# A change to a kernel

A Trainium2 kernel in raw Bass. Each change is traced through the code before it is run; then its result is given, and at the end why.

## The kernel

This version passes the check below. Parts that the changes do not touch are left out, as marked.

~~~python
from contextlib import ExitStack
import concourse.bass as bass
from concourse import mybir
F32 = mybir.dt.float32
BF16 = mybir.dt.bfloat16
I32 = mybir.dt.int32
I8 = mybir.dt.int8
ALU = mybir.AluOpType
ACT = mybir.ActivationFunctionType
AX = mybir.AxisListType
P = 128
HEADS = 8
LN_EPS = 1e-5
LEAK = 0.2
MASKED = -9.0e15
CODE_LO, CODE_HI = -1.0, 4.0
# ... lines 17 to 19 left out
        self.B, self.N, self.D = x.shape
        self.C = self.N // P
        self.F = ff
        self.FC = ff // P
# ... lines 24 to 26 left out
def settle(eng, w):
    eng.sem_inc(w["settled"], 1)
def prepare(nc, z, w, io, keep):
    with ExitStack() as ctx:
        def sb(name, shape, dt=F32):
            return ctx.enter_context(nc.sbuf_tensor(name, shape, dt))
        def sem(name):
            return keep.enter_context(nc.semaphore(name))
        D, R = z.D, z.R
# ... lines 36 to 47 left out
        ps = ctx.enter_context(nc.psum_tensor("prep_ps", [P, 4, 512], F32))
# ... lines 49 to 52 left out
        mult = sem("prep_mult")
# ... lines 54 to 79 left out
        def _(sp):
            for dst, src in loads[0::2]:
                sp.dma_start(dst, src).then_inc(loaded, 16)
# ... lines 83 to 93 left out
        def _(act):
# ... lines 95 to 98 left out
            act.copy(raw1_t[:, :], ps[:, 0, 0:D]).then_inc(copied, 1)
            act.copy(raw2_t[:, :], ps[:, 1, 0:D]).then_inc(copied, 1)
            act.copy(right[:, 0:D], raw2[:, :]).then_inc(copied, 1)
            act.wait_ge(mult, 1)
            act.copy(right[:, D:D + 2], ps[:, 2, 0:2]).then_inc(copied, 1)
            act.wait_ge(mult, 2)
            act.copy(w["wcat"][:, :], ps[:, 3, 0:D + 4]).then_inc(done, 1)
        @block.tensor
        def _(pe):
# ... lines 108 to 112 left out
            pe.matmul(ps[:, 2, 0:2], raw2_t[:, :], a2[:, :], start=True, stop=True).then_inc(mult, 1)
            pe.wait_ge(copied, 4)
            pe.matmul(ps[:, 3, 0:D + 4], raw1_t[:, :], right[:, :], start=True, stop=True).then_inc(mult, 1)
        @block.vector
        def _(dve):
# ... lines 118 to 136 left out
            then(dve.scalar_tensor_tensor(out=acc[:, :], in0=part[:, :], scalar=e[0:3, 1:2], in1=acc[:, :],
                                          op0=ALU.mult, op1=ALU.add))
            then(dve.scalar_tensor_tensor(out=acc[:, :], in0=part2[:, :], scalar=e[0:3, 2:3], in1=acc[:, :],
                                          op0=ALU.mult, op1=ALU.add))
            then(dve.tensor_copy(w["bias3"][:, :], acc[:, :]))
def graph_layer(nc, z, w, io, xs, codes, spread, keep):
    with ExitStack() as ctx:
        def sb(name, shape, dt=F32):
            return ctx.enter_context(nc.sbuf_tensor("a_" + name, shape, dt))
        def ps(name, shape, dt=F32):
            return ctx.enter_context(nc.psum_tensor("a_" + name, shape, dt))
        def sem(name):
            return keep.enter_context(nc.semaphore("a_" + name))
        B, N, D, C, FC = z.B, z.N, z.D, z.C, z.FC
        adj_in = sb("adj_in", [P, C, N], I32)
# ... lines 152 to 164 stand in the diff
        total = [sb(f"total{k}", [P, C]) for k in range(2)]
        inv = [sb(f"inv{k}", [P, C]) for k in range(2)]
        y = [sb(f"y{k}", [P, C, D]) for k in range(2)]
        stats = [sb(f"stats{k}", [P, C, 6]) for k in range(2)]
        mv = [sb(f"mv{k}", [P, C, 2]) for k in range(2)]
        lnv = [sb(f"lnv{k}", [P, C]) for k in range(2)]
        rstd = [sb(f"rstd{k}", [P, C]) for k in range(2)]
        shift = [sb(f"shift{k}", [P, C]) for k in range(2)]
        h = sb("h", [P, C, D])
        h_t = sb("h_t", [P, N])
        hid = sb("hid", [P, FC, N])
        sq_dump = sb("sq_dump", [P, C, N], BF16)
        pair = ps("pair", [P, 2, 512])
        turn = ps("turn", [P, 512])
        row = [ps(f"row{k}", [P, 512]) for k in range(2)]
        out = ps("out", [P, 512])
        mid = [ps(f"mid{k}", [P, 512]) for k in range(2)]
        code_ps = pair[:, :, :].rearrange("p a n -> p (a n)").bitcast(BF16).rearrange("p (c n) -> p c n", c=C)
        adj_loaded, x_loaded, xs_loaded = sem("adj_loaded"), sem("x_loaded"), sem("xs_loaded")
        code_ready = sem("code_ready")
# ... lines 185 to 191 stand in the diff
        negated = [sem(f"negated{k}") for k in range(2)]
        max_ready = [sem(f"max_ready{k}") for k in range(2)]
        leak_ready = [sem(f"leak_ready{k}") for k in range(2)]
        score_ready = [sem(f"score_ready{k}") for k in range(2)]
        exp_ready = [sem(f"exp_ready{k}") for k in range(2)]
        inv_ready = [sem(f"inv_ready{k}") for k in range(2)]
        scaled = [sem(f"scaled{k}") for k in range(2)]
        hw_done, hw_ready = sem("hw_done"), sem("hw_ready")
        round2_done = sem("round2_done")
        summed = [sem(f"summed{k}") for k in range(2)]
# ... lines 202 to 205 left out
        shift_ready = [sem(f"shift_ready{k}") for k in range(2)]
        centred = [sem(f"centred{k}") for k in range(2)]
        gained = [sem(f"gained{k}") for k in range(2)]
        norm_ready = [sem(f"norm_ready{k}") for k in range(2)]
        h_turned, h_t_ready = sem("h_turned"), sem("h_t_ready")
        mid_done, hid_ready = sem("mid_done"), sem("hid_ready")
# ... lines 212 to 242 stand in the diff
            def turn_h(b):
                pe.wait_ge(norm_ready[0], b + 1)
                pe.wait_ge(summed[1], b)
                for c in range(C):
                    mm = pe.transpose(out[:, c * P:(c + 1) * P], h[:, c, :], ident[:, :])
# ... lines 248 to 254 stand in the diff
                mm.then_inc(code_turned, 1)
            def x_weights(b):
                pe.wait_ge(x_t_ready, b + 1)
                pe.wait_ge(codes_kept, b + 1)
                for c in range(C):
                    at = (c % 2) * (D + 4)
                    mm = pe.matmul(pair[:, c // 2, at:at + D + 4], x_t[:, c * P:(c + 1) * P], w["wcat"][:, :],
                                   start=True, stop=True)
# ... lines 263 to 270 stand in the diff
                pe.wait_ge(masked[k], C * b)
                for c in range(C):
                    mm = pe.transpose(row[k][:, c * P:(c + 1) * P], s1[c].to_broadcast([P, P]), ident[:, :])
                mm.then_inc(row_ready[k], 1)
            def feed_up(b, f):
                if f == 0:
                    pe.wait_ge(h_t_ready, b + 1)
                if f >= 2 or not (isinstance(b, int) and b == 0):
                    pe.wait_ge(hid_ready, FC * b + f - 1)
                pe.matmul(mid[f % 2][:, :], w["wff1"][0][:, f * P:(f + 1) * P], h_t[:, :],
                          start=True, stop=True).then_inc(mid_done, 1)
            def feed_down(b):
                pe.wait_ge(hid_ready, FC * b + FC)
                for c in range(C):
                    pe.matmul(out[:, c * D:(c + 1) * D], w["ones3"][:, :], w["bias3"][:, 0:D], start=True, stop=False)
                    for f in range(FC):
                        mm = pe.matmul(out[:, c * D:(c + 1) * D], hid[:, f, c * P:(c + 1) * P], w["wff2"][0][:, f, :],
                                       start=False, stop=(f == FC - 1))
                mm.then_inc(ff_done, 1)
            def round_two(b):
                pe.wait_ge(exp_ready[1], C * b + C)
                pe.wait_ge(scaled[1], b + 1)
                for ic in range(C):
                    for jc in range(C):
                        mm = pe.matmul(turn[:, ic * D:(ic + 1) * D], att[1][:, jc, ic * P:(ic + 1) * P], hw_n[:, jc, :],
                                       start=(jc == 0), stop=(jc == C - 1))
                mm.then_inc(round2_done, 1)
            def round_one(b):
                pe.wait_ge(exp_ready[0], C * b + C)
                pe.wait_ge(scaled[0], b + 1)
                for ic in range(C):
                    at = (ic % 2) * (D + 2)
                    for jc in range(C):
# ... lines 304 to 377 stand in the diff
                act.activation(hid[:, f, :], mid[f % 2][:, :], ACT.Relu, bias=w["bff1"][0][:, f:f + 1]).then_inc(hid_ready, 1)
            def exps(k, b):
                act.wait_ge(max_ready[k], b + 1)
                act.wait_ge(inv_ready[k], b)
                for c in range(C):
                    act.wait_ge(score_ready[k], C * b + c + 1)
                    act.activation(att[k][:, c, :], att[k][:, c, :], ACT.Exp, bias=neg_max[k][:, c:c + 1],
                                   accum_out=total[k][:, c:c + 1]).then_inc(exp_ready[k], 1)
            def rstds(k, b):
                act.wait_ge(mv_ready[k], C * b + C)
                act.activation(lnv[k][:, :], mv[k][:, :, 1], ACT.Ln, bias=w["eps"][:, :]).then_inc(ln_done[k], 1)
                act.wait_ge(ln_done[k], b + 1)
                act.wait_ge(shift_ready[k], b)
                act.wait_ge(centred[k], C * b)
                act.activation(rstd[k][:, :], lnv[k][:, :], ACT.Exp, scale=-0.5).then_inc(rstd_ready[k], 1)
# ... lines 393 to 403 stand in the diff
                settle(dve, w)
# ... lines 405 to 420 stand in the diff
                dve.wait_ge(inv_ready[k], b + 1)
                dve.wait_ge(free, b)
                for c in range(C):
                    mm = dve.tensor_scalar(dst[:, c, :], src[:, c, 0:dst.shape[2]], inv[k][:, c:c + 1], None, ALU.mult)
                mm.then_inc(scaled[k], 1)
            def norm_stats(k, b):
                dve.wait_ge(summed[k], b + 1)
                for c in range(C):
                    dve.bn_stats(stats[k][:, c, :], y[k][:, c, :]).then_inc(stats_ready[k], 1)
                dve.wait_ge(shift_ready[k], b)
                dve.wait_ge(ln_done[k], b)
                dve.wait_ge(stats_ready[k], C * b + C)
                settle(dve, w)
                for c in range(C):
                    dve.bn_aggr(mv[k][:, c, :], stats[k][:, c, :]).then_inc(mv_ready[k], 1)
            def norm_shift(k, b):
                dve.wait_ge(rstd_ready[k], b + 1)
# ... lines 438 to 501 stand in the diff
                if free is not None:
                    pool.wait_ge(free, value)
                    pool.wait_ge(summed[1], value)
                settle(pool, w)
                pool.tensor_tensor(dst, y[k][:, :, :], gain, ALU.mult).then_inc(gained[k], 1)
# ... lines 507 to 537 stand in the diff
            return ctx.enter_context(nc.sbuf_tensor("b_" + name, shape, dt))
        def ps(name, shape, dt=F32):
            return ctx.enter_context(nc.psum_tensor("b_" + name, shape, dt))
        B, N, D, C, H, DH, R = z.B, z.N, z.D, z.C, HEADS, z.DH, z.R
        G, GH = 2, HEADS // 2
        S = G * C
# ... lines 544 to 547 left out
        q_stack = [sb(f"q_stack{k}", [K + 2, H, N], BF16) for k in range(2)]
        k_stack = [sb(f"k_stack{k}", [K + 2, H, N], BF16) for k in range(2)]
        x_own = sb("x_own", [P, C, D])
        x_t = sb("x_t", [P, N])
        parts = [sb(f"parts{k}", [P, 3, N], BF16) for k in range(2)]
        rest = [sb(f"rest{k}", [P, N]) for k in range(2)]
# ... lines 554 to 569 left out
        rstd = sb("rstd", [P, C])
        shift = sb("shift", [P, C])
# ... lines 572 to 584 left out
        def sem(name):
            if name not in made:
                made[name] = keep.enter_context(nc.semaphore("b_" + name))
            return made[name]
# ... lines 589 to 601 left out
        def reads_before(path, b, name):
# ... lines 603 to 608 left out
            first, each = count(2, 99), count(3, 99) - count(2, 99)
# ... lines 610 to 618 left out
        def past(eng, sem, value):
            if not isinstance(value, int) or value > 0:
                eng.wait_ge(sem, value)
        def moved(b, par, s, by):
            return b + (s + by) // S, (par + (s + by) // S) % 2, (s + by) % S
        def at_most(value, bound):
            return min(value, bound) if isinstance(value, int) else value
        def both_paths(eng, run):
            eng.wait_ge(flagged, 1)
            flag = eng.value_load(general[0:1, 0:1], min_val=0, max_val=1)
            with eng.If(flag):
                run(1, [float(r) for r in range(1, R)] + [None])
            with eng.Else():
                run(0, [1.0])
        block = ctx.enter_context(nc.Block())
        @block.sync
        def _(sp):
# ... lines 636 to 641 stand in the diff
                        stack = (q_stack, k_stack)[n][par]
                        if n == 0:
                            moves = [(0, T, src.rearrange("t d h i -> (t d) h i")),
                                     (T, T + 2 * DH, src[0:2].rearrange("t d h i -> (t d) h i")),
                                     (T + 2 * DH, K, src[0])]
                        else:
                            moves = [(0, T, src[0:1].to_broadcast([3, DH, H, N])),
                                     (T, T + 2 * DH, src[1:2].to_broadcast([2, DH, H, N])),
                                     (T + 2 * DH, K, src[2])]
                        for lo, hi, at in moves:
                            sp.dma_start(stack[lo:hi, :, :], at).then_inc(sem("stacked"), 16)
                def load_tops(t, b, par, g):
                    sp.wait_ge(sem("misc_read"), reads_before(path, t, f"top{g}") + 1)
                    for n in range(2):
                        dst = q_stack[par][K + n:K + n + 1, GH * g:GH * (g + 1), :].rearrange("o h i -> o (h i)")
# ... lines 657 to 662 stand in the diff
                                     parts[n][:, t, :]).then_inc(sem(f"parts_out{n}"), 16)
                def turn(b, par):
                    if live(b + 1):
# ... lines 666 to 674 left out
                turns(sp, turn)
                for n in range(2):
                    sp.wait_ge(sem(f"parts_out{n}"), 48 * B)
            both_paths(sp, run)
        @block.tensor
        def _(pe):
# ... lines 681 to 683 left out
            def run(path, rels):
# ... lines 685 to 696 left out
                def scores(b, par, s, u):
                    if not live(b):
                        return
                    g, c = s // C, s % C
                    if c == 0 and u == 0:
                        pe.wait_ge(sem(f"tops_in{g}"), 32 * (b + 1))
                    past(pe, sem("exp_ready"), 2 * (S * b + s) + u - 1)
                    for k in range(2):
                        h = GH * g + 2 * u + k
                        mm = pe.matmul(score[u][:, k, :], k_stack[par][:, h, c * P:(c + 1) * P], q_stack[par][:, h, :],
                                       start=True, stop=True)
                    mm.then_inc(sem(f"score_ready{u}"), 1)
# ... lines 709 to 768 left out
                def turn(b, par):
# ... lines 770 to 788 left out
        def _(act):
            def run(path, rels):
                NR = len(rels)
                def exps(b, s, u):
                    if not live(b):
                        return
                    if u == 0:
                        past(act, sem("picked_used"), NR * (S * b + s - 1))
                    act.wait_ge(sem(f"score_ready{u}"), S * b + s + 1)
                    act.activation(prob[s % 2][:, 2 * u:2 * u + 2, :], score[u][:, :, :], ACT.Exp,
                                   scale=float(DH) ** -0.5).then_inc(sem("exp_ready"), 1)
# ... lines 800 to 814 left out
                def item(t, par, name, by):
# ... lines 816 to 826 left out
                    elif name in ("q", "k"):
                        n = "qk".index(name)
                        act.wait_ge(sem(f"parts_out{n}"), 48 * b)
                        act.activation(parts[n][:, 0, :], misc[:, :], ACT.Identity,
                                       bias=w["b" + name][:, :]).then_inc(sem(f"part0_ready{n}"), 1)
# ... lines 832 to 853 left out
                        act.wait_ge(sem("gained"), b)
# ... lines 855 to 860 left out
                def rstds(b):
                    if live(b):
                        act.wait_ge(sem("mv_ready"), C * b + C)
                        act.activation(lnv[:, :], mv[:, :, 1], ACT.Ln, bias=w["eps"][:, :]).then_inc(sem("ln_done"), 1)
                        act.wait_ge(sem("ln_done"), b + 1)
                        act.wait_ge(sem("centred"), C * b)
                        act.activation(rstd[:, :], lnv[:, :], ACT.Exp, scale=-0.5).then_inc(sem("rstd_ready"), 1)
                def turn(b, par):
# ... lines 869 to 889 left out
        def _(dve):
# ... lines 891 to 896 left out
            def run(path, rels):
# ... lines 898 to 971 left out
                        dve.wait_ge(sem("gained"), b)
# ... lines 973 to 977 left out
                        dve.wait_ge(sem("shift_ready"), b)
# ... lines 979 to 985 left out
                        dve.wait_ge(sem("centred"), C * b)
                        dve.scalar_tensor_tensor(out=shift[:, :], in0=mv[:, :, 0], scalar=-1.0, in1=rstd[:, :],
                                                 op0=ALU.mult, op1=ALU.mult).then_inc(sem("shift_ready"), 1)
                def turn(b, par):
# ... lines 990 to 1013 left out
        def _(pool):
# ... lines 1015 to 1022 left out
            def run(path, rels):
                NR = len(rels)
                def pick(b, par, s):
# ... lines 1026 to 1028 left out
                    for rel in range(NR):
# ... lines 1030 to 1032 left out
                        for hh in range(POOL_HEADS):
                            pool.wait_ge(sem("exp_ready"), 2 * (S * b + s) + hh // 2 + 1)
                            pool.tensor_tensor(picked[(NR * s + rel) % 2][:, hh, :], prob[s % 2][:, hh, :], m[:, s % C, :],
                                               ALU.mult).then_inc(sem("picked_pool"), 1)
# ... lines 1037 to 1041 left out
                def norm_apply(b):
                    if not live(b):
                        return
                    pool.wait_ge(sem("shift_ready"), b + 1)
                    settle(pool, w)
                    for c in range(C):
                        pool.tensor_scalar(y[:, c, :], y[:, c, :], rstd[:, c:c + 1], shift[:, c:c + 1],
                                           ALU.mult, ALU.add).then_inc(sem("centred"), 1)
                    pool.wait_ge(sem("centred"), C * b + C)
                    settle(pool, w)
                    gain = w["ln"][:, 4, :].unsqueeze(1).to_broadcast([P, C, D])
                    bias = w["ln"][:, 5, :].unsqueeze(1).to_broadcast([P, C, D])
                    pool.tensor_tensor(xs[:, b, :, :], y[:, :, :], gain, ALU.mult).then_inc(sem("gained"), 1)
                    pool.wait_ge(sem("gained"), b + 1)
                    settle(pool, w)
                    pool.tensor_tensor(xs[:, b, :, :], xs[:, b, :, :], bias, ALU.add).then_inc(sem("normed"), 1)
                def turn(b, par):
# ... lines 1059 to 1066 left out
def feed_forward(nc, z, w, xs, out, keep):
    with ExitStack() as ctx:
        def sb(name, shape, dt=F32):
            return ctx.enter_context(nc.sbuf_tensor("c_" + name, shape, dt))
        def ps(name, shape, dt=F32):
            return ctx.enter_context(nc.psum_tensor("c_" + name, shape, dt))
        def sem(name):
            return keep.enter_context(nc.semaphore("c_" + name))
        B, N, D, C, FC = z.B, z.N, z.D, z.C, z.FC
# ... lines 1076 to 1083 left out
        rstd = sb("rstd", [P, C])
        shift = sb("shift", [P, C])
        turn = ps("turn", [P, 512])
        mid = [ps(f"mid{k}", [P, 512]) for k in range(FC)]
        down = ps("down", [P, 512])
        own, turned, x_t_ready = sem("own"), sem("turned"), sem("x_t_ready")
        mid_done = [sem(f"mid_done{f}") for f in range(FC)]
        hid_ready = [sem(f"hid_ready{f}") for f in range(FC)]
        down_done, summed, stats_ready, mv_ready = sem("down_done"), sem("summed"), sem("stats_ready"), sem("mv_ready")
        ln_done, rstd_ready, shift_ready = sem("ln_done"), sem("rstd_ready"), sem("shift_ready")
        centred, gained, normed, stored = sem("centred"), sem("gained"), sem("normed"), sem("stored")
# ... lines 1095 to 1101 stand in the diff
        def _(sp):
            def step(t, first, second):
                if second:
                    sp.wait_ge(normed, t)
                    settle(sp, w)
                    sp.dma_start(out[t - 1, :, :].rearrange("(p c) d -> p c d", c=C), res[:, :, :]).then_inc(stored, 16)
            steps(sp, step)
            sp.wait_ge(stored, 16 * B)
        @block.tensor
        def _(pe):
            def step(t, first, second):
                if first:
# ... lines 1114 to 1118 left out
                if second:
                    pe.wait_ge(summed, t - 1)
                    pe.wait_ge(hid_ready[FC - 1], t)
# ... lines 1122 to 1128 left out
                if first:
                    pe.wait_ge(x_t_ready, t + 1)
                    for f in range(FC):
                        pe.wait_ge(hid_ready[f], t)
                        pe.matmul(mid[f][:, :], w["wff1"][1][:, f * P:(f + 1) * P], x_t[:, :],
                                  start=True, stop=True).then_inc(mid_done[f], 1)
            steps(pe, step)
        @block.scalar
        def _(act):
            def step(t, first, second):
                if first:
                    act.wait_ge(turned, t)
                    act.copy(x_own[:, :, :], xs[:, t, :, :]).then_inc(own, 1)
                    act.wait_ge(turned, t + 1)
                    act.wait_ge(mid_done[FC - 1], t)
                    act.copy(x_t[:, :], turn[:, :]).then_inc(x_t_ready, 1)
                if first:
                    act.wait_ge(down_done, t)
                    for f in range(FC):
                        act.wait_ge(mid_done[f], t + 1)
                        act.activation(hid[:, f, :], mid[f][:, :], ACT.Gelu, bias=w["bff1"][1][:, f:f + 1]).then_inc(hid_ready[f], 1)
                if second:
                    act.wait_ge(mv_ready, C * t)
                    act.activation(lnv[:, :], mv[:, :, 1], ACT.Ln, bias=w["eps"][:, :]).then_inc(ln_done, 1)
                    act.wait_ge(ln_done, t)
                    act.wait_ge(centred, C * (t - 1))
                    act.activation(rstd[:, :], lnv[:, :], ACT.Exp, scale=-0.5).then_inc(rstd_ready, 1)
            steps(act, step)
        @block.vector
        def _(dve):
            def step(t, first, second):
                if second:
                    b = t - 1
                    dve.wait_ge(down_done, t)
                    dve.wait_ge(gained, b)
                    dve.tensor_tensor(y[:, :, :], down[:, :].rearrange("p (c d) -> p c d", c=C), xs[:, b, :, :],
                                      ALU.add).then_inc(summed, 1)
                    dve.wait_ge(summed, t)
                    for c in range(C):
                        dve.bn_stats(stats[:, c, :], y[:, c, :]).then_inc(stats_ready, 1)
                    dve.wait_ge(shift_ready, b)
# ... lines 1170 to 1174 left out
                    dve.wait_ge(centred, C * b)
                    dve.scalar_tensor_tensor(out=shift[:, :], in0=mv[:, :, 0], scalar=-1.0, in1=rstd[:, :],
                                             op0=ALU.mult, op1=ALU.mult).then_inc(shift_ready, 1)
            steps(dve, step)
        @block.gpsimd
        def _(pool):
            def step(t, first, second):
                if second:
                    b = t - 1
                    pool.wait_ge(shift_ready, t)
                    settle(pool, w)
                    for c in range(C):
                        pool.tensor_scalar(y[:, c, :], y[:, c, :], rstd[:, c:c + 1], shift[:, c:c + 1],
                                           ALU.mult, ALU.add).then_inc(centred, 1)
                    pool.wait_ge(centred, C * t)
                    gain = w["ln"][:, 6, :].unsqueeze(1).to_broadcast([P, C, D])
                    bias = w["ln"][:, 7, :].unsqueeze(1).to_broadcast([P, C, D])
                    pool.wait_ge(stored, 16 * b)
                    pool.tensor_tensor(res[:, :, :], y[:, :, :], gain, ALU.mult).then_inc(gained, 1)
                    pool.wait_ge(gained, t)
                    pool.tensor_tensor(res[:, :, :], res[:, :, :], bias, ALU.add).then_inc(normed, 1)
# ... lines 1196 to 1200 left out
def build(nc, io, out, upto=9):
    z = Sizes(io["x"], io["L0_gnn_w_ff1"].shape[1], io["L1_gnn_Wv"].shape[0])
    with ExitStack() as keep:
        def sb(name, shape, dt=F32, till=keep):
            return till.enter_context(nc.sbuf_tensor(name, shape, dt))
        xs = sb("xs", [P, z.B, z.C, z.D])
        codes = sb("codes", [P, z.B, z.C, z.N], I8)
# ... lines 1208 to 1241 left out
def kernel(**inputs):
# ... lines 1243 to 1246 left out
    arrays, io = {}, {}
    for name in INPUTS:
        a = np.ascontiguousarray(inputs[name])
        arrays["in_" + name] = a
        io[name] = nc.dram_tensor("in_" + name, a.shape, mybir.dt.from_np(a.dtype), kind="ExternalInput").ap()
# ... lines 1252 to 1255 left out
~~~

## The check

Each version is built for the chip and then run in the instruction-level simulator with its race detector on. The run must end, and the outputs must be finite and agree with the reference within bounds. A version can fail by a data race, a semaphore race, a deadlock, NaN or inf, wrong values, a read of memory that it has not written, or a refusal by the build. The simulator fills memory that was never written with NaN and refuses most reads of bytes that still belong to an earlier tile. The race detector takes semaphore waits and drains, with what follows from them, as order. Queue order serves between TensorE's matmuls and transposes, except in the row-tile case below; on another engine it does not order a compute instruction's write after an earlier compute instruction's read, whatever the distance. It also counts as data races, when nothing orders them, two engines on one PSUM bank and 32-partition quadrant, reads included; two matmuls from different row tiles of one tiling mode into one bank and quadrant; and two Pool instructions in which different Q7 cores both read or both write the same 16 partitions, the cores being counted from each operand's start partition. A wait on an engine's compute instruction covers its earlier compute instructions. Most reads of SBUF or PSUM bytes last written under another tensor's name are refused, padding included.

## Change 1, to the kernel above

~~~diff
--- before.py
+++ after.py
@@ -152,13 +152,15 @@
         code = sb("code", [P, C, N], BF16)
         x_in = sb("x_in", [P, C, D])
         x_t = sb("x_t", [P, N])
-        xw = sb("xw", [P, C, D + 4])
+        xw = sb("xw", [P, B, C, D + 4])
+        s1_own = sb("s1_own", [P, C, 1])
+        s2_own = sb("s2_own", [P, C])
         xw_n = sb("xw_n", [P, C, D + 2])
         hw = sb("hw", [P, C, D + 2])
         hw_n = sb("hw_n", [P, C, D])
         no_edge = sb("no_edge", [P, C, N], BF16)
         att = [sb(f"att{k}", [P, C, N]) for k in range(2)]
-        leaked = [sb(f"leaked{k}", [P, N]) for k in range(2)]
+        leaked = [[sb(f"leaked{k}{c}", [P, N]) for c in range(2)] for k in range(2)]
         top = [sb(f"top{k}", [P, C]) for k in range(2)]
         neg_top = [sb(f"neg_top{k}", [P, C]) for k in range(2)]
         neg_max = [sb(f"neg_max{k}", [P, C]) for k in range(2)]
@@ -185,7 +187,7 @@
         code_turned, codes_kept = sem("code_turned"), sem("codes_kept")
         flag_ready = sem("flag_ready")
         x_turned, x_t_ready = sem("x_turned"), sem("x_t_ready")
-        xw_done, xw_ready = sem("xw_done"), sem("xw_ready")
+        xw_done, xw_ready, s1_ready, s2_ready = sem("xw_done"), sem("xw_ready"), sem("s1_ready"), sem("s2_ready")
         row_ready = [sem(f"row_ready{k}") for k in range(2)]
         edge_ready = sem("edge_ready")
         masked = [sem(f"masked{k}") for k in range(2)]
@@ -212,31 +214,40 @@
         ff_done = sem("ff_done")
         block = ctx.enter_context(nc.Block())
         def steps(eng, step):
-            for t in range(3):
-                step(t, True, t >= 1, t >= 2)
-            with eng.Fori(3, B) as t:
-                step(t, True, True, True)
-            step(B, False, True, True)
-            step(B + 1, False, False, True)
+            for t in range(4):
+                step(t, True, t >= 1, t >= 2, t >= 3, True)
+            with eng.Fori(4, B - 1) as t:
+                step(t, True, True, True, True, True)
+            for t in range(B - 1, B + 3):
+                step(t, t < B, t - 1 < B, t - 2 < B, True, False)
+        def encode(eng, b, chunks):
+            eng.wait_ge(adj_loaded, 16 * b + 16)
+            eng.wait_ge(code_turned, b)
+            settle(eng, w)
+            for c in chunks:
+                eng.tensor_scalar(code[:, c, :].rearrange("p (k q) -> p k q", k=C),
+                                  adj_in[:, c, :].rearrange("p (q k) -> p k q", k=C),
+                                  CODE_HI, CODE_LO, ALU.min, ALU.max).then_inc(code_ready, 1)
         @block.sync
         def _(sp):
-            def step(t, first, second, feed):
-                if first:
-                    sp.wait_ge(x_turned, t)
-                    settle(sp, w)
-                    sp.dma_start(x_in[:, :, :], io["x"][t, :, :].rearrange("(p c) d -> p c d", c=C)).then_inc(x_loaded, 16)
-                    sp.wait_ge(code_ready, C * t)
-                    settle(sp, w)
-                    sp.dma_start(adj_in[:, :, :], io["adj"][t, :, :].rearrange("(p c) j -> p c j", c=C)).then_inc(adj_loaded, 16)
-                    sp.dma_start(xs[:, t, :, :], io["x"][t, :, :].rearrange("(p c) d -> p c d", c=C)).then_inc(xs_loaded, 16)
-            steps(sp, step)
+            def load(t):
+                sp.wait_ge(x_turned, t)
+                settle(sp, w)
+                sp.dma_start(x_in[:, :, :], io["x"][t, :, :].rearrange("(p c) d -> p c d", c=C)).then_inc(x_loaded, 16)
+                sp.wait_ge(code_ready, C * t)
+                settle(sp, w)
+                sp.dma_start(adj_in[:, :, :], io["adj"][t, :, :].rearrange("(p c) j -> p c j", c=C)).then_inc(adj_loaded, 16)
+                sp.dma_start(xs[:, t, :, :], io["x"][t, :, :].rearrange("(p c) d -> p c d", c=C)).then_inc(xs_loaded, 16)
+            load(0)
+            with sp.Fori(1, B) as t:
+                load(t)
         @block.tensor
         def _(pe):
             ident, ident_b = w["ident"], w["ident_b"]
             def turn_x(b):
                 pe.wait_ge(x_loaded, 16 * b + 16)
-                if not (isinstance(b, int) and b < 2):
-                    pe.wait_ge(summed[0], b - 1)
+                if not (isinstance(b, int) and b < 3):
+                    pe.wait_ge(summed[0], b - 2)
                 for c in range(C):
                     mm = pe.transpose(turn[:, c * P:(c + 1) * P], x_in[:, c, :], ident[:, :])
                 mm.then_inc(x_turned, 1)
@@ -248,7 +259,10 @@
                 mm.then_inc(h_turned, 1)
             def turn_codes(b):
                 pe.wait_ge(code_ready, C * b + C)
-                pe.wait_ge(hw_ready, b)
+                if isinstance(b, int) and b < 2:
+                    pe.wait_ge(xw_ready, b)
+                else:
+                    pe.wait_ge(hw_ready, b - 1)
                 for jc in range(C):
                     for ic in range(C):
                         mm = pe.transpose(code_ps[:, jc, ic * P:(ic + 1) * P], code[:, ic, jc * P:(jc + 1) * P], ident_b[:, :])
@@ -263,8 +277,8 @@
                 mm.then_inc(xw_done, 1)
             def spread_row(k, b):
                 if k == 0:
-                    pe.wait_ge(xw_ready, b + 1)
-                    s1 = [xw[:, c, D + 3:D + 4] for c in range(C)]
+                    pe.wait_ge(s1_ready, b + 1)
+                    s1 = [s1_own[:, c, :] for c in range(C)]
                 else:
                     pe.wait_ge(hw_ready, b + 1)
                     s1 = [hw[:, c, D + 1:D + 2] for c in range(C)]
@@ -304,74 +318,88 @@
                         mm = pe.matmul(pair[:, ic // 2, at:at + D + 2], att[0][:, jc, ic * P:(ic + 1) * P], xw_n[:, jc, :],
                                        start=(jc == 0), stop=(jc == C - 1))
                 mm.then_inc(hw_done, 1)
-            def step(t, first, second, feed):
-                if first:
+            def step(t, begin, first, second, feed, more):
+                if begin:
                     turn_x(t)
+                if second:
+                    spread_row(1, t - 2)
                 if feed:
-                    turn_h(t - 2)
-                if second:
-                    spread_row(1, t - 1)
-                if first:
+                    turn_h(t - 3)
+                if begin:
                     turn_codes(t)
+                if feed:
+                    feed_up(t - 3, 0)
+                    feed_up(t - 3, 1)
+                if begin:
                     x_weights(t)
                 if feed:
-                    feed_up(t - 2, 0)
-                    feed_up(t - 2, 1)
+                    feed_up(t - 3, 2)
+                    feed_up(t - 3, 3)
+                if second:
+                    if not begin:
+                        pe.wait_ge(summed[0], t - 2)
+                    round_two(t - 2)
+                if feed:
+                    feed_down(t - 3)
+                if begin:
+                    spread_row(0, t)
                 if first:
-                    spread_row(0, t)
-                if feed:
-                    feed_up(t - 2, 2)
-                    feed_up(t - 2, 3)
-                    feed_down(t - 2)
-                if second:
-                    if not first:
-                        pe.wait_ge(summed[0], t - 1)
-                    round_two(t - 1)
-                if first:
-                    round_one(t)
+                    if begin:
+                        pe.wait_ge(xw_ready, t + 1)
+                    round_one(t - 1)
             steps(pe, step)
         @block.scalar
         def _(act):
-            def step(t, first, second, feed):
-                if first:
+            def step(t, begin, first, second, feed, more):
+                if second:
+                    act.wait_ge(hw_done, t - 1)
+                    act.wait_ge(scaled[1], t - 2)
+                    act.copy(hw[:, :, :].rearrange("p (a c) d -> p a (c d)", a=2),
+                             pair[:, :, 0:2 * (D + 2)]).then_inc(hw_ready, 1)
+                if begin:
                     act.wait_ge(x_turned, t + 1)
                     act.wait_ge(xw_done, t)
                     act.copy(x_t[:, :], turn[:, :]).then_inc(x_t_ready, 1)
-                if second:
-                    act.wait_ge(hw_done, t)
-                    act.wait_ge(scaled[1], t - 1)
-                    act.copy(hw[:, :, :].rearrange("p (a c) d -> p a (c d)", a=2),
-                             pair[:, :, 0:2 * (D + 2)]).then_inc(hw_ready, 1)
                 if feed:
-                    act.wait_ge(h_turned, t - 1)
-                    act.wait_ge(mid_done, FC * (t - 2))
+                    act.wait_ge(h_turned, t - 2)
+                    act.wait_ge(mid_done, FC * (t - 3))
                     act.copy(h_t[:, :], out[:, :]).then_inc(h_t_ready, 1)
-                if first:
+                if begin:
                     act.wait_ge(code_turned, t + 1)
                     act.copy(codes[:, t, :, :], code_ps[:, :, :]).then_inc(codes_kept, 1)
+                if feed:
+                    hidden(t - 3, 0)
+                    hidden(t - 3, 1)
+                if begin:
                     act.wait_ge(xw_done, t + 1)
-                    act.wait_ge(scaled[0], t)
+                    both = pair[:, :, 0:2 * (D + 4)]
                     act.wait_ge(row_ready[0], t)
-                    act.copy(xw[:, :, :].rearrange("p (a c) d -> p a (c d)", a=2),
-                             pair[:, :, 0:2 * (D + 4)]).then_inc(xw_ready, 1)
+                    act.copy(s1_own[:, :, :].rearrange("p (a c) o -> p a c o", a=2),
+                             both.rearrange("p a (c d) -> p a c d", c=2)[:, :, :, D + 3:D + 4]).then_inc(s1_ready, 1)
+                    act.copy(xw[:, t, :, :].rearrange("p (a c) d -> p a (c d)", a=2), both).then_inc(xw_ready, 1)
+                if second:
+                    exps(1, t - 2)
                 if feed:
-                    hidden(t - 2, 0)
-                    hidden(t - 2, 1)
-                if second:
-                    exps(1, t - 1)
-                if feed:
-                    hidden(t - 2, 2)
-                    hidden(t - 2, 3)
+                    hidden(t - 3, 2)
+                    hidden(t - 3, 3)
                 if first:
+                    exps(0, t - 1)
+                if second:
+                    rstds(0, t - 2)
+                    centre(0, t - 2)
+                if begin:
                     act.wait_ge(codes_kept, t + 1)
                     act.wait_ge(flag_ready, t)
                     act.activation(sq_dump[:, :, :], codes[:, t, :, :], ACT.Square, bias=w["minus_half"][:, :],
                                    accum_out=spread[:, bass.ds(t, 1)]).then_inc(flag_ready, 1)
-                    exps(0, t)
                 if feed:
-                    rstds(1, t - 2)
-                if second:
-                    rstds(0, t - 1)
+                    rstds(1, t - 3)
+                    centre(1, t - 3)
+            def centre(k, b):
+                act.wait_ge(shift_ready[k], b + 1)
+                for c in range(C):
+                    act.activation(y[k][:, c, :], y[k][:, c, :], ACT.Identity, bias=shift[k][:, c:c + 1],
+                                   scale=rstd[k][:, c:c + 1]).then_inc(centred[k], 1)
             def hidden(b, f):
                 act.wait_ge(mid_done, FC * b + f + 1)
                 act.wait_ge(ff_done, b)
@@ -393,11 +421,12 @@
             steps(act, step)
         @block.vector
         def _(dve):
-            def scores(k, b, s2):
+            def reach(k, b):
                 dve.wait_ge(row_ready[k], b + 1)
                 dve.wait_ge(edge_ready, b + 1)
                 if k == 0:
                     dve.wait_ge(hw_done, b)
+                    dve.wait_ge(s2_ready, b + 1)
                 else:
                     dve.wait_ge(round2_done, b)
                 dve.wait_ge(exp_ready[k], C * b)
@@ -405,16 +434,18 @@
                 for c in range(C):
                     dve.tensor_tensor_reduce(att[k][:, c, :], row[k][:, :], no_edge[:, c, :], 1.0, LOWEST,
                                              ALU.add, ALU.max, top[k][:, c:c + 1]).then_inc(masked[k], 1)
+            def negate(k, b, s2):
                 dve.wait_ge(masked[k], C * b + C)
                 dve.scalar_tensor_tensor(out=neg_top[k][:, :], in0=top[k][:, :], scalar=-1.0, in1=s2,
                                          op0=ALU.mult, op1=ALU.subtract).then_inc(negated[k], 1)
                 dve.wait_ge(negated[k], b + 1)
                 dve.scalar_tensor_tensor(out=neg_max[k][:, :], in0=neg_top[k][:, :], scalar=LEAK, in1=neg_top[k][:, :],
                                          op0=ALU.mult, op1=ALU.min).then_inc(max_ready[k], 1)
+            def combine(k, b, s2):
                 for c in range(C):
                     dve.wait_ge(leak_ready[k], C * b + c + 1)
                     dve.scalar_tensor_tensor(out=att[k][:, c, :], in0=att[k][:, c, :], scalar=s2[:, c:c + 1],
-                                             in1=leaked[c % 2][:, :], op0=ALU.add, op1=ALU.max).then_inc(score_ready[k], 1)
+                                             in1=leaked[k][c % 2][:, :], op0=ALU.add, op1=ALU.max).then_inc(score_ready[k], 1)
             def scale(k, b, src, dst, free):
                 dve.wait_ge(exp_ready[k], C * b + C)
                 dve.reciprocal(inv[k][:, :], total[k][:, :]).then_inc(inv_ready[k], 1)
@@ -438,64 +469,61 @@
                 dve.wait_ge(centred[k], C * b)
                 dve.scalar_tensor_tensor(out=shift[k][:, :], in0=mv[k][:, :, 0], scalar=-1.0, in1=rstd[k][:, :],
                                          op0=ALU.mult, op1=ALU.mult).then_inc(shift_ready[k], 1)
-            def step(t, first, second, feed):
-                if second:
-                    scores(1, t - 1, hw[:, :, D])
+            def step(t, begin, first, second, feed, more):
+                if begin and isinstance(t, int) and t == 0:
+                    encode(dve, 0, range(C // 2))
+                if second:
+                    reach(1, t - 2)
+                    negate(1, t - 2, hw[:, :, D])
                 if first:
-                    dve.wait_ge(codes_kept, t + 1)
-                    dve.tensor_scalar(no_edge[:, :, :], codes[:, t, :, :], 0.0, MASKED, ALU.is_le, ALU.mult).then_inc(edge_ready, 1)
-                if second:
-                    scale(1, t - 1, hw, hw_n, round2_done)
+                    dve.wait_ge(xw_ready, t)
+                    dve.wait_ge(max_ready[0], t - 1)
+                    dve.wait_ge(score_ready[0], C * (t - 1))
+                    dve.wait_ge(leak_ready[0], C * (t - 1))
+                    settle(dve, w)
+                    dve.tensor_copy(s2_own[:, :], xw[:, t - 1, :, D + 2]).then_inc(s2_ready, 1)
+                    dve.wait_ge(codes_kept, t)
+                    dve.tensor_scalar(no_edge[:, :, :], codes[:, t - 1, :, :], 0.0, MASKED, ALU.is_le, ALU.mult).then_inc(edge_ready, 1)
+                if second:
+                    combine(1, t - 2, hw[:, :, D])
                 if first:
-                    scores(0, t, xw[:, :, D + 2])
+                    reach(0, t - 1)
+                    negate(0, t - 1, s2_own[:, :])
+                if second:
+                    scale(1, t - 2, hw, hw_n, round2_done)
+                if first:
+                    combine(0, t - 1, s2_own)
+                if more:
+                    encode(dve, t + 1, range(C // 2))
+                if first:
+                    scale(0, t - 1, xw[:, t - 1, :, :], xw_n, hw_done)
+                if second:
+                    dve.wait_ge(round2_done, t - 1)
+                    dve.wait_ge(xs_loaded, 16 * (t - 1))
+                    dve.wait_ge(gained[0], t - 2)
+                    dve.tensor_tensor(y[0][:, :, :], turn[:, :].rearrange("p (c d) -> p c d", c=C), xs[:, t - 2, :, :],
+                                      ALU.add).then_inc(summed[0], 1)
+                    norm_stats(0, t - 2)
+                    norm_shift(0, t - 2)
                 if feed:
-                    dve.wait_ge(ff_done, t - 1)
-                    dve.wait_ge(gained[1], t - 2)
+                    dve.wait_ge(ff_done, t - 2)
+                    dve.wait_ge(gained[1], t - 3)
                     dve.tensor_tensor(y[1][:, :, :], out[:, :].rearrange("p (c d) -> p c d", c=C), h[:, :, :],
                                       ALU.add).then_inc(summed[1], 1)
-                    norm_stats(1, t - 2)
-                if first:
-                    scale(0, t, xw, xw_n, hw_done)
-                if feed:
-                    norm_shift(1, t - 2)
-                if second:
-                    dve.wait_ge(round2_done, t)
-                    dve.wait_ge(xs_loaded, 16 * t)
-                    dve.wait_ge(gained[0], t - 1)
-                    dve.tensor_tensor(y[0][:, :, :], turn[:, :].rearrange("p (c d) -> p c d", c=C), xs[:, t - 1, :, :],
-                                      ALU.add).then_inc(summed[0], 1)
-                    norm_stats(0, t - 1)
-                    norm_shift(0, t - 1)
+                    norm_stats(1, t - 3)
+                    norm_shift(1, t - 3)
             steps(dve, step)
         @block.gpsimd
         def _(pool):
-            def encode(b):
-                pool.wait_ge(adj_loaded, 16 * b + 16)
-                pool.wait_ge(code_turned, b)
-                settle(pool, w)
-                for c in range(C):
-                    pool.tensor_scalar(code[:, c, :].rearrange("p (k q) -> p k q", k=C),
-                                       adj_in[:, c, :].rearrange("p (q k) -> p k q", k=C),
-                                       CODE_HI, CODE_LO, ALU.min, ALU.max).then_inc(code_ready, 1)
-            def leak(k, b, s2, t):
+            def leak(k, b, s2):
                 for c in range(C):
                     pool.wait_ge(masked[k], C * b + c + 1)
-                    if c >= 2:
+                    if not (isinstance(b, int) and C * b + c < 2):
                         pool.wait_ge(score_ready[k], C * b + c - 1)
-                    elif k == 0:
-                        if not (isinstance(t, int) and t == 0):
-                            pool.wait_ge(score_ready[1], C * b)
-                    else:
-                        pool.wait_ge(score_ready[0], C * b + C)
                     settle(pool, w)
-                    pool.tensor_scalar(leaked[c % 2][:, :], att[k][:, c, :], s2[:, c:c + 1], LEAK,
+                    pool.tensor_scalar(leaked[k][c % 2][:, :], att[k][:, c, :], s2[:, c:c + 1], LEAK,
                                        ALU.add, ALU.mult).then_inc(leak_ready[k], 1)
             def norm_apply(k, b, dst, free, value):
-                pool.wait_ge(shift_ready[k], b + 1)
-                settle(pool, w)
-                for c in range(C):
-                    pool.tensor_scalar(y[k][:, c, :], y[k][:, c, :], rstd[k][:, c:c + 1], shift[k][:, c:c + 1],
-                                       ALU.mult, ALU.add).then_inc(centred[k], 1)
                 pool.wait_ge(centred[k], C * b + C)
                 gain = w["ln"][:, 2 * k, :].unsqueeze(1).to_broadcast([P, C, D])
                 bias = w["ln"][:, 2 * k + 1, :].unsqueeze(1).to_broadcast([P, C, D])
@@ -507,31 +535,20 @@
                 pool.wait_ge(gained[k], b + 1)
                 settle(pool, w)
                 pool.tensor_tensor(dst, dst, bias, ALU.add).then_inc(norm_ready[k], 1)
-            def step(t, first, second, feed):
-                if first and isinstance(t, int) and t == 0:
-                    encode(0)
-                if second:
-                    leak(1, t - 1, hw[:, :, D], t)
+            def step(t, begin, first, second, feed, more):
+                if begin and isinstance(t, int) and t == 0:
+                    encode(pool, 0, range(C // 2, C))
+                if second:
+                    leak(1, t - 2, hw[:, :, D])
                 if first:
-                    leak(0, t, xw[:, :, D + 2], t)
-                    if isinstance(t, int):
-                        if t + 1 < B:
-                            encode(t + 1)
-                    else:
-                        encode_next(t)
+                    leak(0, t - 1, s2_own)
+                if more:
+                    encode(pool, t + 1, range(C // 2, C))
+                if second:
+                    norm_apply(0, t - 2, h[:, :, :], h_turned, t - 2)
                 if feed:
-                    norm_apply(1, t - 2, xs[:, t - 2, :, :], None, None)
-                if second:
-                    norm_apply(0, t - 1, h[:, :, :], h_turned, t - 1)
-            def encode_next(t):
-                encode(t + 1)
-            for t in range(3):
-                step(t, True, t >= 1, t >= 2)
-            with pool.Fori(3, B - 1) as t:
-                step(t, True, True, True)
-            step(B - 1, True, True, True)
-            step(B, False, True, True)
-            step(B + 1, False, False, True)
+                    norm_apply(1, t - 3, xs[:, t - 3, :, :], None, None)
+            steps(pool, step)
 def attention(nc, z, w, xs, codes, spread, scratch, keep):
     with ExitStack() as ctx:
         def sb(name, shape, dt=F32):
@@ -636,6 +653,7 @@
             def run(path, rels):
                 def load_stacks(b, par):
                     past(sp, sem("score_ready1"), S * (b - 1))
+                    settle(sp, w)
                     for n in range(2):
                         sp.wait_ge(sem(f"parts_out{n}"), 48 * (b + 1))
                         src = scratch[par, n]
@@ -657,6 +675,7 @@
                         sp.dma_start(dst, top_t[g][n * GH * C:(n + 1) * GH * C, :]).then_inc(sem(f"tops_in{g}"), 16)
                 def store_parts(b, par, n):
                     past(sp, sem("stacked"), 96 * (b - 1))
+                    settle(sp, w)
                     for t in range(3):
                         sp.wait_ge(sem(f"part{t}_ready{n}"), b + 1)
                         sp.dma_start(scratch[par, n, t].rearrange("d h i -> h d i"),
@@ -1095,7 +1114,8 @@
         block = ctx.enter_context(nc.Block())
         def steps(eng, step):
             step(0, True, False)
-            with eng.Fori(1, B) as t:
+            step(1, True, True)
+            with eng.Fori(2, B) as t:
                 step(t, True, True)
             step(B, False, True)
         @block.sync
~~~

### Trace

1. Hunks in the diff's order.
- SBUF: `xw` becomes `[P, B, C, D + 4]`; `s1_own` and `s2_own` are new; `leaked` becomes two per layer.
- Semaphores: `s1_ready` and `s2_ready` are new.
- `steps`: four stages; trips 0..3, a loop over 4..B-2, then B-1..B+2. `encode` is shared by DVE and Pool, half the chunks each.
- Sync: loads get their own loop. PE: `turn_x`, `turn_codes` and `spread_row` waits and the step order (banks `pair`, `turn`, `row`, `out`, `mid`).
- ACT: new order, a separate copy of s1, and `centre` on `y[k]`. DVE: `scores` split into `reach`/`negate`/`combine`, plus the `s2_own` copy.
- Pool: `leak` waits change, centring is removed, `steps` is reused.
- Attention: two `settle(sp, w)`. Feed-forward: trip 1 is peeled.

2. Trip counts. At t=0 only `begin` holds; at t=3 all hold. At t=B-1 `begin` is true and `more` false, so encode(B) is never asked for. At t=B the last `first` runs (b=B-1), at B+1 the last `second`, at B+2 the last `feed`. `encode(t + 1)` runs for t=0..B-2, and encode(0) separately: B in all, against B loads. The counts agree.

3. `code_ready` now has two incrementing engines. Can another mix of increments meet `code_ready, C * b + C`? With C=4, DVE gives 2 and Pool 2 per batch. Neither may encode b+1 before `eng.wait_ge(code_turned, b)` with that argument, and `turn_codes(b)` increments it only after all 4(b+1). So 4(b+1) always means the same set, and no wait asks for an intermediate value. Sync's `code_ready, C * t` is a full batch too. The two engines write separate `code[:, c, :]` chunks.

4. Bank pair `pair`. Order on PE in trip t: turn_codes(t), x_weights(t), round_one(t-1). turn_codes(1) waits `xw_ready` 1, since no round_one has run. turn_codes(2) waits `hw_ready` 1, the copy of round_one(0) at ACT trip 2. turn_codes(t) waits t-1, the copy of round_one(t-2). x_weights waits `codes_kept` t+1. round_one waits `xw_ready, t + 1`, incremented by the second of two ACT reads, so that wait covers the s1 read too. At t=B there is no such wait, but spread_row(1, B-2) has waited `hw_ready` B-1, which frees the bank. Ordered throughout.

5. Bank `turn`. turn_x(3) waits `summed[0]` 1, the read of round_two(0) made in trip 2; turn_x(t) waits t-2. Trips 0..2 have no earlier round_two, and x_weights has already waited for the x_t copy. round_two(t-2) follows x_weights(t), hence `x_t_ready`; without `begin` it waits `summed[0], t - 2`, the read of round_two(t-3). Closed.

6. `row[0]`, `out`, `mid`. spread_row(0,t) waits `masked[0]` C*t, the reads of reach(0,t-1) at DVE trip t, which need nothing later on PE. turn_h(t-3) waits `summed[1]` t-3. feed_up 2 and 3 wait for hidden 0 and 1, which ACT issues before its `xw_done, t + 1` wait; feed_up 0 and 1 precede x_weights on PE. No cycle there.

7. s1. ACT writes `s1_own` after `row_ready[0], t`, so transposes of batch t-1 have read it. `spread_row` waits `s1_ready, b + 1`. The 4-D view has shape [P,2,2,1] on both sides.

8. `s2_own`, one buffer read by DVE and Pool. For batch t-1 the copy waits `max_ready[0], t - 1`, `score_ready[0], C * (t - 1)` and `leak_ready[0], C * (t - 1)`: negate, combine and leak of batch t-2 have ended. `xw_ready, t` covers the source. Does Pool see the new value? `reach(0)` waits `s2_ready, b + 1` before its reduces, and `leak` waits `masked[0]`. Yes. `xw` has a slot per batch, so no slot is rewritten.

9. `no_edge` is overwritten in trip t after reach(1, t-2) read it on DVE. Queue order would not serve for that write. `negate(1, ...)` between them waits `masked[1], C*b + C`; reach(0, t-2) was waited for in trip t-1's negate.

10. `leaked[k][c % 2]`. Its previous reader is combine number C*b+c-2, and Pool waits `score_ready[k], C * b + c - 1`, exactly that count. Only the very first two chunks skip the wait. The buffers are now per layer, so waits across layers are unnecessary.

11. `centre` on ACT. It waits `shift_ready[k], b + 1`; that DVE operation comes after `rstd_ready`, and the bn_stats reads of `y` came before it. In-place writes increment `centred`; Pool waits C*b+C before reading `y`. DVE's next shift waits `centred` C*b, and the next sum waits `gained`. The next `rstds` writes `lnv` after the preceding `centre` has waited for a shift, hence for the Exp that read `lnv`. Identity with per-partition scale and bias is the affine that the Trainium skill's ScalarE page gives.

12. Deadlock, middle trip t. ACT: hw copy (needs round_one(t-2)), x_t, h_t, codes, hidden 0/1, xw, exps(1), hidden 2/3, exps(0), rstds(0), centre(0), Square, rstds(1), centre(1). DVE: reach/negate(1), s2 and edges, combine(1), reach(0), scale(1), combine(0), encode, scale(0), sum 0, norm 0, sum 1, norm 1. exps(1) needs combine(1); scale(1) needs exps(1); exps(0) needs combine(0), after scale(1). Encode needs turn_codes(t), early on PE, and load t+1, whose two waits end in trips t-1 and t. Sum 0 needs round_two, whose inputs are scale(1) and exps(1); shift 0 needs rstds(0), ahead of centre(0). All of these run forward.

13. Pool in trip t: leak(1), leak(0), encode, norm_apply(0,t-2), norm_apply(1,t-3). norm_apply(0) waits `summed[1]` t-2, DVE's sum 1 of the same trip, which needs `gained[1]` t-3 from Pool trip t-1 and `ff_done` t-2. feed_down needs turn_h(t-3), whose norm_ready comes from Pool trip t-1. `h` is thus overwritten after `h_turned` and the sum's read. At t=B+1 the value is B-1, met in DVE trip B+1; at B+2 turn_h(B-1) and feed finish alone.

14. `xs_loaded` is shared by loads possibly in flight together; the skill's DMA page warns of counts filled by a later DMA. By sum 0 of trip t, DVE has waited for codes of batch t-1 or later, hence for adjacency load t-1, issued on SP after the xs load of batch t-2. The check's rule is that a wait on an engine's compute instruction covers its earlier compute instructions; whether it extends to DMAs is not stated. The change also makes the wait one trip later than before.

15. Space. `xw` grows by (B-1)·2112 bytes if D=128, and `leaked` by 4 KiB. B is not printed and the weight tensors are left out, so no total can be formed. PSUM stays at 8 banks.

16. Remaining hunks. `settle` only adds an increment in sync's stream and removes no wait. Peeling feed-forward's trip 1 runs the same body with t=1, then 2..B-1.

17. Forecast: no unordered access, no cycle and no count off by one shows. The riskiest new access is the rewriting of `s2_own` while Pool still leaks the previous batch, closed by `dve.wait_ge(leak_ready[0], C * (t - 1))`. The remaining doubts are the unseen SBUF total and the detector's view of `code_ready` with two engines. A pass is expected.

Verdict before the run: it passes the check (chance of passing: 75 in 100).

### Result

The version passed the check.

## Why change 1 passed

A near version failed with a data race:

~~~text
PsumBankConflict: PSUM bank conflict (core 0): PE WRITE(a_pair) and the earlier Activation READ(a_pair) both use PSUM bank 0, partitions 0-31, and nothing orders them: the earlier instruction is Activation instruction #24 and engine PE is only synchronized with Activation instructions through #23.
Prior Instruction I-942 : ACT TensorCopy out=[dt.float32@a_xw_set:[[8448, 128], [1, 528]]] in=[dt.float32@a_pair_set:[[1024, 128], [512, 2], [1, 264]]]  update:S[a_xw_ready]++1
[cut]
~~~

From that version to this one:

~~~diff
--- before.py
+++ after.py
@@ -260,5 +260,7 @@
             def turn_codes(b):
                 pe.wait_ge(code_ready, C * b + C)
-                if not (isinstance(b, int) and b < 2):
+                if isinstance(b, int) and b < 2:
+                    pe.wait_ge(xw_ready, b)
+                else:
                     pe.wait_ge(hw_ready, b - 1)
                 for jc in range(C):
@@ -420,5 +422,5 @@
         @block.vector
         def _(dve):
-            def reach(k, b, s2):
+            def reach(k, b):
                 dve.wait_ge(row_ready[k], b + 1)
                 dve.wait_ge(edge_ready, b + 1)
@@ -472,5 +474,5 @@
                     encode(dve, 0, range(C // 2))
                 if second:
-                    reach(1, t - 2, hw[:, :, D])
+                    reach(1, t - 2)
                     negate(1, t - 2, hw[:, :, D])
                 if first:
@@ -486,5 +488,5 @@
                     combine(1, t - 2, hw[:, :, D])
                 if first:
-                    reach(0, t - 1, s2_own)
+                    reach(0, t - 1)
                     negate(0, t - 1, s2_own[:, :])
                 if second:
~~~

The change reads the `x_weights` result in `pair` twice on ACT in each batch: first the small copy into `s1_own` (`s1_ready`), then the full copy into `xw` (`xw_ready`). `spread_row(0, t)` now waits only `s1_ready`, so PE can run ahead while the second read is still open. After trip 0 the next PE write into `pair` is `turn_codes(1)`; in later trips with `begin` it is `round_one`, which waits `xw_ready, t + 1`.

In trip 1 no `round_one` has run, so no `hw_ready` value can cover that read. The line that covers it is `pe.wait_ge(xw_ready, b)` under `if isinstance(b, int) and b < 2`. From batch 2 on, `hw_ready, b - 1` does so: that copy follows `round_one(b - 2)`, which itself waited `xw_ready`.

The near version skipped any such wait for `b < 2`. Its message names the ACT copy that updates `a_xw_ready`, instruction #24, against a PE write of `a_pair`, with PE ordered only through #23. #23 is likely the `s1_own` copy that `spread_row(0, 0)` waited for, and the PE write is likely `turn_codes(1)`; the message names neither. `code_ready` does not help, because `encode` waits for no `xw` copy.

The deciding rule comes from the message and the stated check, and the PSUM page agrees: two engines on one bank and quadrant need an order, reads included. The other three differences drop an argument of `reach`, in its definition and its two calls, and play no part.

On a chip. No chip run of this version is shown, and a pass in the simulator leaves that open.

The trace in hindsight. The forecast was right, and step 4 decided it: "turn_codes(1) waits `xw_ready` 1, since no round_one has run" is exactly what the near version lacks.

Step 14 is false in the last trip that runs sum 0: "DVE has waited for codes of batch t-1 or later". At t=B+1 `first` is off, so the last wait was for batch B-1, which is t-2, and there is no load t-1. The sum there is still safe: its `xs_loaded` value is 16·B, the total of all loads. Step 2's "At t=0 only `begin` holds" overlooks `more`, which is also true there; its count of encodes already relies on that.

Step 17 ranked `s2_own` as the riskiest access; the near run shows the bank in step 4 failing.

Step 15 left the SBUF total open. The message's row of 8448 over 528 gives B = 16, so `xw` grows by 31,680 bytes. The pass settles the space and, for the checker, `code_ready` and `xs_loaded`.

To carry over. When one PSUM evacuation is split into two reads with separate semaphores, check that the next TensorE write into that bank waits for the last read, above all in the first trips where the usual semaphore has not yet counted.
